# A change to a kernel

A Trainium2 kernel in raw Bass. Each change is traced through the code before it is run; then its result is given, and at the end why.

## The inputs

From the reference program:

~~~python
kernel_name = 'mk_gnn_preln_d4_gnn_r8_636a00'
~~~

The reference program's inputs, by name, type and shape:

~~~text
x: float32 [6250, 128]
src: int32 [106250]
dst: int32 [106250]
edge_attr3_4x1: float32 [106250, 4, 1]
edge_type_64: int32 [106250]
edge_weight1: float32 [106250, 1]
L0_gnn_W_self0: float32 [128, 128]
L0_gnn_W_neigh0: float32 [128, 128]
L0_gnn_b0: float32 [128]
L0_gnn_W_self1: float32 [128, 128]
L0_gnn_W_neigh1: float32 [128, 128]
L0_gnn_b1: float32 [128]
L0_gnn_W_self2: float32 [128, 128]
L0_gnn_W_neigh2: float32 [128, 128]
L0_gnn_b2: float32 [128]
L1_gnn_coeffs_t: float32 [3]
L1_gnn_lin_weight: float32 [3, 128, 128]
L1_gnn_lin_bias: float32 [3, 128]
L1_gnn_att_src: float32 [3, 1, 4, 32]
L1_gnn_att_dst: float32 [3, 1, 4, 32]
L3_gnn_weight: float32 [16, 128, 128]
L3_gnn_w_comp: float32 [64, 16]
L3_gnn_h_bias: float32 [128]
L3_gnn_loop_weight: float32 [128, 128]
~~~

## The kernel

This version passes the check below. Parts that the changes do not touch are left out, as marked.

~~~python
from contextlib import ExitStack
import concourse.bass as bass
from concourse import mybir
F32 = mybir.dt.float32
BF16 = mybir.dt.bfloat16
I32 = mybir.dt.int32
ALU = mybir.AluOpType
ACT = mybir.ActivationFunctionType
AX = mybir.AxisListType.X
P = 128
NODES = 6250
FEAT = 128
HEADS = 4
HC = FEAT // HEADS
EDGES = 106250
RELS = 64
BASES = 16
COEFS = 3
BLOCKS = -(-NODES // P)
LAST = NODES - (BLOCKS - 1) * P
ROWS = BLOCKS * P
EP = P
EC = -(-EDGES // EP)
CT = 10
CU = 6
CHUNKS = -(-EC // (CT * CU)) * CU
CI = CHUNKS // CU
CB = CT * BLOCKS
EW = CHUNKS * CT
SU = 10
SI = -(-EC // SU)
SPARE = EP * EC - EDGES
LIVE = EC - SPARE
PART_RUNS = [(0, 112), (112, P - 1)]
UNROLL = 16
HALF = UNROLL // 2
MAX_TILES = (EDGES + BLOCKS * P) // P
TILES = -(-MAX_TILES // UNROLL) * UNROLL
ITERS = TILES // UNROLL
RING = 4
W = 8
AUX = FEAT + HEADS
GB = 7
GI = BLOCKS // GB
BIG = float(2.0 ** 100)
TINY = float(2.0 ** -126)
LN_EPS = 1e-5
SLOPE = 0.2
assert 0 <= SPARE < EC and CI * CU * CT == EW and EC <= EW and GB * GI == BLOCKS
assert TILES % 8 == 0 and TILES // 8 <= P and CB <= 512
SUMS = ["sage0 F", "sage1 F", "sage2 F", "gat F",
        "rk0 F", "rk0 R", "rk1 F", "rk1 R", "rk2 F", "rk2 R", "rk3 F", "rk3 R", "rel F"]
SCALED = SUMS[3:]
ROWS_NAMED = ["sage0 F", "rk0 F", "rk0 R", "rel F"]
QUAD = 4
QUADS = TILES // QUAD
QRING = 4
WINDOW = 8
WINDOWS = TILES // WINDOW
SLOTS = 9
SLOT_BANKS = 3
PAD_BLOCKS = 44
assert TILES % PAD_BLOCKS == 0 and PAD_BLOCKS < BLOCKS
SUM_WORDS = (BLOCKS + SLOTS - 1) * AUX
WHOLE = [(0, BLOCKS)]
SEVENTHS = [(n * GB, (n + 1) * GB) for n in range(GI)]
THIRDS = [(0, 17), (17, 33), (33, BLOCKS)]
TABLES = {"sage0": WHOLE, "sage1": SEVENTHS, "sage2": SEVENTHS, "gat": SEVENTHS, "peak": WHOLE,
          "rk0": WHOLE, "rk1": THIRDS, "rk2": THIRDS, "rk3": THIRDS}
PAUSES = {"sage0 F": 5, "sage1 F": 4, "sage2 F": 14, "peak F": SI - 23}
def gnn_kernel(nc, x, src, dst, edge_attr, edge_type, edge_weight, W_self0, W_neigh0, b0, W_self1,
               W_neigh1, b1, W_self2, W_neigh2, b2, coeffs, lin_weight, lin_bias, att_src, att_dst,
               rel_weight, w_comp, h_bias, loop_weight, out):
    with ExitStack() as ctx:
        def sb(name, shape, dt=F32):
            return ctx.enter_context(nc.sbuf_tensor(name, shape, dt))
        def sem(name):
            return ctx.enter_context(nc.semaphore(name))
        def dram(name, shape, dt=F32):
            return nc.dram_tensor(name, shape, dt, kind="Internal").ap()
# ... lines 81 to 89 left out
        X = sb("X", [P, BLOCKS, FEAT])
        H = sb("H", [P, BLOCKS, FEAT])
        work = sb("work", [P, 2 * SUM_WORDS])
        K = work[:, 0:BLOCKS * FEAT].rearrange("p (b f) -> p b f", f=FEAT)
        sums_flat = {"R": work[:, 0:SUM_WORDS], "F": work[:, SUM_WORDS:]}
        SUM_OF = {key: flat.rearrange("p (b f) -> p b f", f=AUX)[:, 0:BLOCKS, :] for key, flat in sums_flat.items()}
        ACC, ACC_R = SUM_OF["F"], SUM_OF["R"]
        lists = {"F": sb("list_F", [P, TILES, W]), "R": sb("list_R", [P, TILES, W])}
        rows_of_list = {"F": sb("rows_F", [P, TILES], I32), "R": sb("rows_R", [P, TILES], I32)}
        slot_of = {"F": sb("slot_F", [1, TILES], I32), "R": sb("slot_R", [1, TILES], I32)}
        rows = sb("rows", [P, UNROLL, AUX])
        onehot = sb("onehot", [P, UNROLL, P])
        iota_i = sb("iota_i", [P, P], I32)
        part_i = sb("part_i", [P, 1], I32)
        iota = sb("iota", [P, P])
# ... lines 105 to 107 left out
        ident = sb("ident", [P, P])
# ... lines 109 to 119 left out
        PEAK = sb("PEAK", [P, BLOCKS, HEADS])
        ADM = sb("ADM", [P, BLOCKS, 2 * HEADS])
        REC = sb("REC", [P, BLOCKS, HEADS])
# ... lines 123 to 139 left out
        PARTS = 3
        NV = PARTS * 2 * HEADS
        groups_bf = hflat[:, 0:2 * RING * P].bitcast(BF16)
        onehot4 = groups_bf[:, 0:2 * RING * P].rearrange("p (s t e) -> p s t e", s=2, t=RING)
        member4 = groups_bf[:, 2 * RING * P:].rearrange("p (s t e) -> p s t e", s=2, t=RING)
        at = 2 * RING * P
        ADM_PARTS = hflat[:, at:at + BLOCKS * NV // 2].bitcast(BF16).rearrange("p (b k h) -> p b k h", b=BLOCKS, k=PARTS)
# ... lines 147 to 152 left out
        W_REL = work[:, 0:RELS * FEAT]
        W_MIX = work[:, 2048:2048 + RELS * FEAT]
        K_LAST = work[:, 8704:8704 + BLOCKS * FEAT].rearrange("p (b f) -> p b f", f=FEAT)
        SQ = 4 * 512
        stage = lists["R"][:, :, :].rearrange("p t w -> p (t w)")[:, 0:3 * SQ].rearrange("p (s n) -> p s n", s=3)
        bases_sb = work[0:BASES, 2048 + RELS * FEAT:2048 + RELS * FEAT + 4096].rearrange("b (i o) -> b i o", o=32)
        def place(at, n, dt=F32, p=EP):
            v = work[0:p, at:at + n]
            return v if dt == F32 else v.bitcast(dt)
# ... lines 162 to 171 left out
        earlier, ones, zeros = (work[:, at:at + n // 2].bitcast(BF16) for at, n in ((EW * 15, P), (EW * 15 + 64, P), (EW * 15 + 128, 512)))
# ... lines 173 to 175 left out
        member_bf = work[0:EP, 850:850 + CU * CB // 2].bitcast(BF16).rearrange("p (s n) -> p s n", s=CU)
        rank_t = work[0:EP, 2330:2330 + CB]
        carry = work[:, 2830:2830 + BLOCKS]
# ... lines 179 to 186 left out
        tile_slot_i = work[:, 11516:11524].bitcast(I32)
        tile_cmp = work[:, 11100:11100 + 8 * BLOCKS].rearrange("p (t b) -> p t b", b=BLOCKS)
        ps = ctx.enter_context(nc.psum_tensor("ps", [P, 8, 512], F32))
        half_of = [ps[:, SLOT_BANKS * n:SLOT_BANKS * (n + 1), :] for n in range(2)]
        raw_blank = sem("raw_blank")
        spare_ready = sem("spare_ready")
        raw_loaded = sem("raw_loaded")
# ... lines 194 to 215 left out
        sums_clear = sem("sums_clear")
# ... lines 217 to 221 left out
        quad_summed = sem("quad_summed")
        window_summed = sem("window_summed")
        window_stored = sem("window_stored")
# ... lines 225 to 230 left out
        share_members = sem("share_members")
        rows_turned = sem("rows_turned")
# ... lines 233 to 259 left out
        written = sem("written")
        def quads_before(name):
            return QUADS * SUMS.index(name)
        def windows_before(name):
            return WINDOWS * SUMS.index(name)
        def quad_of_rows(q):
            return rows[:, q % QRING * QUAD:(q % QRING + 1) * QUAD, :].rearrange("p t f -> p (t f)")
        def quad_there(name, q):
            return 16 * (1 if name == "gat F" else QUAD) * (q // QRING + 1)
        def table_at(eng, name):
            eng.wait_ge(table_written, 16 * parts_through(name))
        def parts_through(name):
            names = list(TABLES)
            return sum(len(TABLES[other]) for other in names[:names.index(name) + 1])
        def blocks_of_tiles(engine, t):
            _, values = nc.values_load_multi_w_load_instructions(
                block_of[0:1, t:t + UNROLL], engines=(engine,), min_val=0, max_val=BLOCKS - 1,
                skip_runtime_bounds_check_because="each is a count of BLOCKS - 1 comparisons")
            return values
        def blocks_of_body(engine, i):
            _, values = nc.values_load_multi_w_load_instructions(
                block_of[0:1, bass.ds(i * UNROLL, UNROLL)], engines=(engine,), min_val=0, max_val=BLOCKS - 1,
                skip_runtime_bounds_check_because="each is a count of BLOCKS - 1 comparisons")
            return values
        def firsts_of(engine, key, w, n):
            _, values = nc.values_load_multi_w_load_instructions(
                slot_of[key][0:1, w * WINDOW:(w + n) * WINDOW].rearrange("o (w j) -> o w j", j=WINDOW)[:, :, 0], engines=(engine,),
                min_val=0, max_val=(BLOCKS - 1) * AUX,
                skip_runtime_bounds_check_because="each is AUX times a count of BLOCKS - 1 comparisons")
            return values
        def slots_of(engine, key, w):
            _, values = nc.values_load_multi_w_load_instructions(
                slot_of[key][0:1, w * WINDOW + 1:(w + 1) * WINDOW], engines=(engine,),
                min_val=0, max_val=2 * 512 + AUX,
                skip_runtime_bounds_check_because="each block has a tile, so that eight tiles in a row are of eight blocks in a row at most")
            return values
# ... lines 296 to 318 left out
            def load_list(k, key):
                for q in range(SU):
                    sp.wait_ge(scattered[q], 16 * len(range(q, EC, SU)) * (k + 1))
                sp.dma_start(lists[key][:, :, :].rearrange("p t w -> p (t w)"),
                             list_dram[key][0:P * TILES, :].rearrange("(p t) w -> p (t w)", p=P)).then_inc(list_loaded, 16)
# ... lines 324 to 385 left out
            def scatter(key, c):
                pool.indirect_dma_start(out=list_dram[key], out_offset=bass.IndirectOffsetOnAxis(ap=to_row[key][:, c:c + 1], axis=0),
                                        in_=lists[key][0:EP, c, :], in_offset=None).then_inc(scattered[c % SU], 16)
# ... lines 389 to 395 left out
            def gathers(name, from_table):
                key, n0 = name[-1], quads_before(name)
                for q in range(QUADS):
                    if n0 + q >= QRING:
                        pool.wait_ge(quad_summed, n0 + q - QRING + 1)
                    for s in range(QUAD):
                        t = q * QUAD + s
                        pool.indirect_dma_start(out=rows[:, t % UNROLL, 0:FEAT], out_offset=None, in_=from_table,
                                                in_offset=bass.IndirectOffsetOnAxis(ap=rows_of_list[key][:, t:t + 1], axis=0)
                                                ).then_inc(quad_landed[name][q % QRING], 16)
            def peak_gathers():
                for q in range(QUADS):
                    if q >= QRING:
                        pool.wait_ge(spilled[q % QRING], 16 * (q // QRING))
                        pool.wait_ge(alphas_moved, q - QRING + 1)
                    for s in range(QUAD):
                        t = q * QUAD + s
                        pool.indirect_dma_start(out=rows[:, t % UNROLL, :], out_offset=None, in_=gat_table,
                                                in_offset=bass.IndirectOffsetOnAxis(ap=rows_of_list["F"][:, t:t + 1], axis=0)
                                                ).then_inc(peak_landed[q % QRING], 16)
# ... lines 416 to 438 left out
        def _(act):
# ... lines 440 to 447 left out
            for view, arr in loads:
                act.dma_start(view, arr).then_inc(weights_loaded, 16)
            act.sem_inc(shares_exp, 1)
            def store_window(key, w, m0, firsts):
                act.wait_ge(window_summed, m0 + w + 1)
                nc.scalar.copy(sums_flat[key][:, bass.ds(firsts[w % 10], SLOTS * AUX)].rearrange("p (k f) -> p k f", k=SLOT_BANKS),
                               half_of[w % 2][:, :, 0:SLOTS * AUX // SLOT_BANKS]).then_inc(window_stored, 1)
            def store_windows(name):
                key, m0 = name[-1], windows_before(name)
                for w in range(WINDOWS):
                    if w % 10 == 0:
                        firsts = firsts_of(mybir.EngineType.Activation, key, w, 10)
                    store_window(key, w, m0, firsts)
            def root_of(k):
                act.wait_ge(variance, k + 1)
                nc.scalar.sqrt(stat[:, 2, :], stat[:, 1, :]).then_inc(root, 1)
            def peak_pass():
                for q in range(QUADS):
                    act.wait_ge(alphas_moved, q + 1)
                    if q >= 2:
                        act.wait_ge(peak_summed, q - 1)
                    for t in range(q * QUAD, (q + 1) * QUAD):
                        for h in range(HEADS - 1):
                            ins = nc.scalar.mul(diag[:, t % (2 * QUAD), h, :], ident[:, :], share[:, t, h:h + 1])
                        ins.then_inc(diag_ready, 1)
            def share_and_sums():
                m0 = windows_before("gat F")
                for i in range(ITERS + 2):
                    for g in range(UNROLL // RING):
                        if i < ITERS:
                            act.wait_ge(rows_turned, i * (UNROLL // RING) + g + 3)
                            nc.scalar.copy(member4[:, g % 2, :, :].rearrange("p t e -> p (t e)"), ps[:, 7, :]).then_inc(turned_copied, 1)
                        if g == 0 and 1 <= i <= ITERS:
                            act.wait_ge(shares_raw, i)
                            nc.scalar.activation(share[:, (i - 1) * UNROLL:i * UNROLL, :], alpha16[:, 1, :, :], ACT.Exp).then_inc(shares_exp, 1)
                        if g % 2 and i >= 2:
                            w = (i - 2) * 2 + g // 2
                            if w % 10 == 0:
                                firsts = firsts_of(mybir.EngineType.Activation, "F", w, 10)
                            store_window("F", w, m0, firsts)
            def copy_turned(k):
                c = GI * k
                for g in range(GI):
                    act.wait_ge(dense_turned, c + g + 1)
                    if g >= 2:
                        act.wait_ge(dense_out, c + g - 1)
                    for n in range(2 if k < 3 else 1):
                        ins = nc.scalar.copy(turned[g % 2][n][:, :, :].rearrange("p g f -> p (g f)"),
                                             ps[:, 2 * n:2 * n + 2, :].rearrange("p k f -> p (k f)")[:, 0:GB * P])
                    ins.then_inc(dense_copied, 1)
# ... lines 498 to 506 left out
            share_and_sums()
            root_of(2)
            for k in range(4):
                for key in "FR":
                    store_windows(f"rk{k} {key}")
            root_of(3)
            for g in range(GI):
                act.wait_ge(dense_turned, GI * 4 + g + 1)
                nc.scalar.copy(H[:, g * GB:(g + 1) * GB, :].rearrange("p g f -> p (g f)"),
                               ps[:, g % 4 * 2:g % 4 * 2 + 2, :].rearrange("p k f -> p (k f)")[:, 0:GB * P]).then_inc(dense_copied, 1)
            store_windows("rel F")
        class Steps:
            def __init__(self, dve):
                self.dve, self.n, self.reg, self.per = dve, 0, None, 0
            def __call__(self, ins, wait=True):
                self.n += 1
                ins.then_inc(step, 1)
                if wait:
                    self.dve.wait_ge(step, self.n if self.reg is None else self.reg * self.per + (self.n - self.skipped))
            def enter(self, reg, per, start=0):
                self.reg, self.per, self.n0, self.skipped = reg, per, self.n, per * start
            def leave(self, trips):
                assert self.n - self.n0 == self.per, (self.n - self.n0, self.per)
                self.n = self.n0 + self.per * trips
                self.reg = None
        @block.vector
        def _(dve):
            v = nc.vector
            def move(into, of):
                return v.tensor_scalar(into, of, 1.0, None, ALU.mult)
            st = Steps(dve)
# ... lines 538 to 541 left out
            dve.wait_ge(iotas, 5)
            st(v.tensor_copy(iota[:, :], iota_i[:, :]), False)
            st(v.tensor_copy(iota_bf[:, :], iota_i[:, :]), False)
            st(v.tensor_copy(part[:, :], part_i[:, :]), False)
            st(v.tensor_copy(tile_no, tile_no_i))
            v.tensor_scalar(ident[:, :], iota[:, :], part[:, 0:1], None, ALU.is_equal).then_inc(consts, 1)
            v.tensor_scalar(earlier[:, :], iota[:, :], part[:, 0:1], None, ALU.is_gt).then_inc(consts, 1)
            v.memset(ones[:, :], 1.0).then_inc(consts, 1)
            v.memset(zeros[:, :], 0.0).then_inc(consts, 1)
# ... lines 551 to 555 left out
                st(v.tensor_copy(lists[key][:, :, 0], rows_of_list["F"][:, :]), False)
                if key == "F":
                    st(v.tensor_scalar(lists[key][:, :, 1], rows_of_list["F"][:, :], float(RELS), None, ALU.mult), False)
# ... lines 559 to 563 left out
            def blocks_of_nodes(key, near):
                st(v.tensor_scalar(key_t, near, 7, None, ALU.arith_shift_right))
                st(v.tensor_copy(hi_f[key], key_t))
# ... lines 567 to 581 left out
            def members(key, i, t, m0):
                dve.wait_ge(chunk_summed, i * CU + (m0 + t + 1))
                hi = hi_f[key][:, bass.ds(i * CU * CT + t * CT, CT)].unsqueeze(2).to_broadcast([EP, CT, BLOCKS])
                v.tensor_tensor(member_bf[:, t, :].rearrange("p (c b) -> p c b", b=BLOCKS), hi,
                                iota[0:EP, 0:BLOCKS].unsqueeze(1).to_broadcast([EP, CT, BLOCKS]),
                                ALU.is_equal).then_inc(chunk_members, 1)
            blocks_of_nodes("F", dst_i)
            for k, key in enumerate("FR"):
# ... lines 590 to 625 left out
                with dve.Fori(0, CI) as i:
# ... lines 627 to 629 left out
                    for t in range(CU):
                        dve.wait_ge(chunk_summed, i * CU + (m0 + t + 1 + CU))
                        rank3 = rank_t.rearrange("p (c b) -> p c b", b=BLOCKS)
                        st(v.tensor_tensor(rank3, ps[0:EP, t % 3, 0:CB].rearrange("p (c b) -> p c b", b=BLOCKS),
                                           carry[0:EP, :].unsqueeze(1).to_broadcast([EP, CT, BLOCKS]), ALU.add))
                        st(v.tensor_tensor(rank_t, rank_t, member_bf[:, t, :], ALU.mult))
                        st(v.tensor_reduce(pos_f[:, t * CT:(t + 1) * CT], rank3, AX, ALU.add), False)
                        v.tensor_tensor(carry, carry, ps[:, 3 + t % 3, 0:BLOCKS], ALU.add).then_inc(chunk_ranked, 1)
                        dve.wait_ge(chunk_ranked, i * CU + (k * CHUNKS + t + 1 + 2))
                    st(v.tensor_copy(key_n, pos_f))
# ... lines 640 to 660 left out
            def name_rows(key, word):
                if word == 1:
                    v.tensor_copy(rows_of_list[key][:, :], lists[key][:, :, 1]).then_inc(rows_named, 1)
                else:
                    v.tensor_copy(rows_of_list[key][:, :], lists[key][:, :, 0]).then_inc(rows_named, 1)
            def wide(a):
                return a.unsqueeze(2).to_broadcast([P, BLOCKS, FEAT])
            def heads(a):
                return a.rearrange("p b (h c) -> p (b h) c", c=HC)
            def over_heads(a):
                return a.rearrange("p b h -> p (b h)").unsqueeze(2).to_broadcast([P, BLOCKS * HEADS, HC])
            def norm_relu(k, K=K, parts=()):
# ... lines 673 to 680 left out
                for lo, hi in parts:
                    v.scalar_tensor_tensor(out=H[:, lo:hi, :], in0=H[:, lo:hi, :], scalar=0.0,
                                           in1=stat[:, 3, lo:hi].unsqueeze(2).to_broadcast([P, hi - lo, FEAT]), op0=ALU.max, op1=ALU.mult).then_inc(dense_in, 1)
                if parts:
                    return None
                return v.scalar_tensor_tensor(out=H[:, :, :], in0=H[:, :, :], scalar=0.0, in1=wide(stat[:, 3, :]), op0=ALU.max, op1=ALU.mult)
            def members_of_window(name, w):
                m0, L = windows_before(name), lists[name[-1]]
                if m0 + w >= 2:
                    dve.wait_ge(window_stored, m0 + w - 1)
                for q in (2 * w, 2 * w + 1):
                    slots = slice(q % QRING * QUAD, (q % QRING + 1) * QUAD)
                    v.tensor_tensor(onehot[:, slots, :], iota[:, :].unsqueeze(1).to_broadcast([P, QUAD, P]),
                                    L[:, q * QUAD:(q + 1) * QUAD, 2].unsqueeze(2).to_broadcast([P, QUAD, P]),
                                    ALU.is_equal).then_inc(quad_members, 1)
            def scale_quad(name, q, weights, aux):
                slots, tiles = slice(q % QRING * QUAD, (q % QRING + 1) * QUAD), slice(q * QUAD, (q + 1) * QUAD)
                dve.wait_ge(quad_landed[name][q % QRING], quad_there(name, q))
                if aux is not None:
                    st(move(rows[:, slots, FEAT:AUX], aux[:, tiles, :]), False)
                at = rows[:, slots, 0:FEAT]
                if weights is None:
                    v.tensor_tensor(at, at, lists[name[-1]][:, tiles, 7].unsqueeze(2).to_broadcast([P, QUAD, FEAT]), ALU.mult).then_inc(quad_scaled, 1)
                else:
                    at = at.rearrange("p t (h c) -> p t h c", c=HC)
                    v.tensor_tensor(at, at, weights[:, tiles, :].unsqueeze(3).to_broadcast([P, QUAD, HEADS, HC]), ALU.mult).then_inc(quad_scaled, 1)
            def sums_begin(name):
                v.memset(SUM_OF[name[-1]][:, 0, :], 0.0).then_inc(sums_clear, 1)
                members_of_window(name, 0)
            def sums_end(name):
                dve.wait_ge(window_stored, windows_before(name) + WINDOWS)
            def block_sums(name, weights=None, aux=None):
                sums_begin(name)
                for w in range(WINDOWS):
                    if name in SCALED:
                        scale_quad(name, 2 * w, weights, aux)
                    if w + 1 < WINDOWS:
                        members_of_window(name, w + 1)
                    if name in SCALED:
                        scale_quad(name, 2 * w + 1, weights, aux)
                sums_end(name)
            def dense(k):
                pair, c = k < 3, GI * k
                def mean_of(g):
                    blocks = slice(g * GB, (g + 1) * GB)
                    if g >= 2:
                        dve.wait_ge(dense_turned, c + g - 1)
                    v.tensor_tensor(means[g % 2][:, :, :], ACC[:, blocks, 0:FEAT],
                                    rdeg[:, blocks].unsqueeze(2).to_broadcast([P, GB, FEAT]), ALU.mult).then_inc(dense_in, 1)
                if pair:
                    mean_of(0)
                    mean_of(1)
                else:
                    dve.sem_inc(dense_in, GI)
                for g in range(GI):
                    dve.wait_ge(dense_out, c + g + 1)
                    hv, bank = H[:, g * GB:(g + 1) * GB, :], 4 + g % 2 * 2
                    done = v.tensor_tensor(hv, ps[:, bank:bank + 2, :].rearrange("p k f -> p (k f)")[:, 0:GB * P].rearrange("p (g f) -> p g f", f=FEAT),
                                           bias[:, k, :].unsqueeze(1).to_broadcast([P, GB, FEAT]), ALU.add)
                    done.then_inc(dense_read, 1)
                    if pair and g + 2 < GI:
                        mean_of(g + 2)
                    if k != 2:
                        dve.wait_ge(dense_read, c + g + 1)
                    if k < 2:
                        v.tensor_scalar(hv, hv, 0.0, None, ALU.max).then_inc(table_ready, 1)
                    elif not pair:
                        dve.sem_inc(table_ready, 1)
                dve.wait_ge(dense_read, c + GI)
            dve.wait_ge(x_loaded, 32)
            dve.wait_ge(blocks_written, 48)
            norm_relu(0, ACC[:, :, 0:FEAT]).then_inc(table_ready, 1)
            for g in range(FEAT // 8):
                dve.wait_ge(rel_mixed, g + 1)
                v.tensor_copy(W_MIX.rearrange("p (r o) -> p o r", o=FEAT)[:, g * 8:(g + 1) * 8, :],
                              ps[:, 6 + g % 2, :].rearrange("p (o r) -> p o r", r=RELS)).then_inc(rel_copied, 1)
            dve.wait_ge(list_loaded, 16)
            st(v.tensor_copy(rows_of_list["F"][:, :], lists["F"][:, :, 1]))
            v.tensor_scalar(rows_of_list["F"][:, :], rows_of_list["F"][:, :], 6, None, ALU.arith_shift_right).then_inc(rows_named, 1)
            st(v.memset(rows[:, :, FEAT:], 1.0), False)
            dve.wait_ge(rel_kept, 16)
            for k in range(3):
                block_sums(f"sage{k} F")
                if k == 0:
                    st(v.tensor_scalar(rdeg[:, :], ACC[:, :, FEAT], 1.0, None, ALU.max))
# ... lines 766 to 776 left out
            st(v.memset(ADM[:, :, HEADS:], -BIG))
            v.tensor_scalar(never, ident[:, :], -BIG, None, ALU.mult).then_inc(peak_consts, 1)
            dve.wait_ge(blocks_loaded, 48)
            def peak_largest(q, j, blk):
                dve.wait_ge(peak_read, q + 1)
                if q or j:
                    dve.wait_ge(peak_added, q * QUAD + j)
                at = ADM[:, bass.ds(blk, 1), HEADS:].rearrange("p b h -> p (b h)")
                v.tensor_tensor(at, at, peak4[:, q % 2, j * HEADS:(j + 1) * HEADS], ALU.max).then_inc(peak_added, 1)
            def peak_operands(q, between):
                slots, tiles = slice(q % 2 * QUAD, (q % 2 + 1) * QUAD), slice(q * QUAD, (q + 1) * QUAD)
                node = lists["F"][:, tiles, 2].unsqueeze(2).to_broadcast([P, QUAD, P])
# ... lines 789 to 799 left out
            def peaks_of(q):
                dve.wait_ge(peak_summed, q + 1)
                v.tensor_reduce(peak4[:, q % 2, :], ps[:, q % 2 * QUAD:(q % 2 + 1) * QUAD, :].rearrange("p k (h e) -> p (k h) e", h=HEADS),
                                AX, ALU.max).then_inc(peak_read, 1)
# ... lines 804 to 806 left out
                def between(j):
                    if q >= 2:
                        peak_largest(q - 2, j, blk[(q - 2) % QRING * QUAD + j])
# ... lines 810 to 819 left out
            table_at(dve, "peak")
            st(v.tensor_tensor(PEAK[:, :, :], ADM[:, :, HEADS:], ADM[:, :, 0:HEADS], ALU.add))
            st(v.scalar_tensor_tensor(out=ADM[:, :, HEADS:], in0=PEAK[:, :, :], scalar=SLOPE, in1=PEAK[:, :, :], op0=ALU.mult, op1=ALU.max))
            st(v.tensor_copy(ident_bf, ident[:, :]), False)
            st(v.tensor_copy(ADM_PARTS[:, :, 0, :], ADM[:, :, :]))
            st(v.tensor_tensor(adm_rest, ADM[:, :, :], ADM_PARTS[:, :, 0, :], ALU.subtract))
            st(v.tensor_copy(ADM_PARTS[:, :, 1, :], adm_rest))
            st(v.tensor_tensor(adm_rest, adm_rest, ADM_PARTS[:, :, 1, :], ALU.subtract))
            st(v.tensor_copy(ADM_PARTS[:, :, 2, :], adm_rest))
            def members_of(i, g):
                dve.wait_ge(rows_turned, i * (UNROLL // RING) + g + 1)
                v.tensor_tensor(onehot4[:, g % 2, :, :], iota[:, :].unsqueeze(1).to_broadcast([P, RING, P]),
                                lists["F"][:, i * UNROLL + g * RING:i * UNROLL + (g + 1) * RING, 2].unsqueeze(2).to_broadcast([P, RING, P]),
                                ALU.is_equal).then_inc(share_members, 1)
            def exponents(i):
                dve.wait_ge(fetched, i + 1)
                v.tensor_copy(parts16.rearrange("p t k h -> p (t k h)"), ps[:, 6, 0:UNROLL * NV]).then_inc(fetch_read, 1)
                dve.wait_ge(fetch_read, i + 2)
                st(v.tensor_tensor(adm16, parts16[:, :, 2, :], parts16[:, :, 1, :], ALU.add))
                st(v.tensor_tensor(adm16, adm16, parts16[:, :, 0, :], ALU.add))
                dve.wait_ge(shares_exp, i + 1)
                st(v.tensor_tensor(alpha16[:, 0, :, :], share[:, i * UNROLL:(i + 1) * UNROLL, :], adm16[:, :, 0:HEADS], ALU.add))
                st(v.scalar_tensor_tensor(out=alpha16[:, 1, :, :], in0=alpha16[:, 0, :, :], scalar=SLOPE, in1=alpha16[:, 0, :, :], op0=ALU.mult, op1=ALU.max))
                st(v.tensor_tensor(alpha16[:, 1, :, :], alpha16[:, 1, :, :], adm16[:, :, HEADS:], ALU.subtract))
                v.tensor_scalar(alpha16[:, 1, :, :], alpha16[:, 1, :, :], 0.0, None, ALU.min).then_inc(shares_raw, 1)
# ... lines 845 to 867 left out
            v.tensor_scalar(H[:, BLOCKS - 1, :], H[:, BLOCKS - 1, :], valid[:, 0:1], None, ALU.mult).then_inc(table_ready, 1)
            dve.wait_ge(table_ready, parts_through("rk0"))
            st(v.tensor_tensor(X[:, :, :], X[:, :, :], H[:, :, :], ALU.add))
            for k in range(4):
                if k:
                    table_at(dve, f"rk{k}")
                for key in "FR":
                    if k == 0 and key == "R":
                        dve.wait_ge(list_loaded, 32)
                        name_rows("R", 0)
                    attr = lists[key][:, :, 3:3 + HEADS]
                    block_sums(f"rk{k} {key}", weights=attr, aux=attr if k == 0 else None)
                n = AUX if k == 0 else FEAT
                for lo, hi in THIRDS:
                    A, count = ACC[:, lo:hi, 0:FEAT], hi - lo
                    st(v.tensor_tensor(ACC[:, lo:hi, 0:n], ACC[:, lo:hi, 0:n], ACC_R[:, lo:hi, 0:n], ALU.add))
                    if k == 0:
                        st(v.tensor_scalar(REC[:, lo:hi, :], ACC[:, lo:hi, FEAT:AUX], TINY, None, ALU.max))
                        st(v.reciprocal(REC[:, lo:hi, :], REC[:, lo:hi, :]))
# ... lines 887 to 890 left out
                    if k < 3:
                        v.tensor_tensor(A, A, H[:, lo:hi, :], ALU.add).then_inc(table_ready, 1)
                    else:
                        st(v.tensor_tensor(X[:, lo:hi, :], X[:, lo:hi, :], A, ALU.add))
# ... lines 895 to 900 left out
            for u in range(4):
                dve.wait_ge(rel_product, u + 1)
                if u == 3:
                    dve.wait_ge(rel_written[0], 16)
                v.tensor_copy(stage[:, u % 3, :], ps[:, 4 * (u % 2):4 * (u % 2) + 4, :].rearrange("p k f -> p (k f)")).then_inc(rel_staged, 1)
            def three_blocks(i, last):
                for n in range(12):
                    dve.wait_ge(rel_product, i * 12 + (5 + n))
                    dve.wait_ge(rel_written[(n + 1) % 3], i * 64 + 16 * ((4 + n) // 3))
                    v.tensor_copy(stage[:, (n + 1) % 3, :], ps[:, 4 * (n % 2):4 * (n % 2) + 4, :].rearrange("p k f -> p (k f)")).then_inc(rel_staged, 1)
                    if n % 4 == 3 and not last:
                        move(held[:, n // 4, :], H[:, bass.ds(i * 3 + (4 + n // 4), 1), :].rearrange("p b f -> p (b f)")).then_inc(block_held, 1)
            with dve.Fori(0, (BLOCKS - 1) // 3 - 1) as i:
                three_blocks(i, False)
            three_blocks((BLOCKS - 1) // 3 - 1, True)
            dve.wait_ge(rel_staged, 4 * BLOCKS)
            for g in range(GI):
                dve.wait_ge(dense_out, GI * 4 + g + 1)
                bank = g % 4 * 2
                v.tensor_tensor(H[:, g * GB:(g + 1) * GB, :], ps[:, bank:bank + 2, :].rearrange("p k f -> p (k f)")[:, 0:GB * P].rearrange("p (g f) -> p g f", f=FEAT),
                                bias[:, 4, :].unsqueeze(1).to_broadcast([P, GB, FEAT]), ALU.add).then_inc(loop_added, 1)
            dve.wait_ge(loop_added, GI)
            block_sums("rel F")
            for lo, hi in THIRDS:
                A, xv = ACC[:, lo:hi, 0:FEAT], X[:, lo:hi, :]
                st(v.tensor_tensor(A, A, H[:, lo:hi, :], ALU.add))
                v.scalar_tensor_tensor(out=xv, in0=A, scalar=0.0, in1=xv, op0=ALU.max, op1=ALU.add).then_inc(result_ready, 1)
        @block.tensor
        def _(pe):
# ... lines 930 to 933 left out
            for k in range(2):
                mm(ps[:, 6, 0:CB], ones[0:EP, :], zeros[0:EP, 0:CB], start=True, stop=False)
                with pe.Fori(0, CI) as i:
                    for t in range(CU):
                        pe.wait_ge(chunk_members, i * CU + (2 * k * CHUNKS + t + 1))
                        mm(ps[:, 6, 0:CB], ones[0:EP, :], member_bf[:, t, :], start=False, stop=False, skip_group_check=True).then_inc(chunk_summed, 1)
                mm(ps[:, 6, 0:CB], ones[0:EP, :], zeros[0:EP, 0:CB], start=False, stop=True).then_inc(counts_closed, 1)
                with pe.Fori(0, CI) as i:
                    for t in range(CU):
# ... lines 943 to 955 left out
            pe.wait_ge(gat_mixed, 4)
            tr(ps[:, 7, 0:FEAT], mean[:, 0, :], ident[:, :]).then_inc(gat_turned, 1)
            for g in range(FEAT // 8):
                pe.wait_ge(bases_loaded, 16 * (g // 4 + 1))
# ... lines 960 to 964 left out
            def sum_quad(name, w, second, width, offsets):
                key, n0, m0 = name[-1], quads_before(name), windows_before(name)
                half = half_of[w % 2].rearrange("p k f -> p (k f)")
                if not second:
                    if w % 2 == 0:
                        offsets["firsts"] = firsts_of(mybir.EngineType.PE, key, w, 2)
                    offsets["slots"] = slots_of(mybir.EngineType.PE, key, w)
                    cleared = SLOTS * AUX // SLOT_BANKS
# ... lines 973 to 976 left out
                if name in SCALED:
                    pe.wait_ge(quad_scaled, n0 - quads_before(SCALED[0]) + q + 1)
                else:
                    pe.wait_ge(quad_members, n0 + q + 1)
                    pe.wait_ge(quad_landed[name][q % QRING], quad_there(name, q))
                for j in range(second * QUAD, (second + 1) * QUAD):
                    s = (w * WINDOW + j) % UNROLL
                    into = half[:, 0:width] if j == 0 else half[:, bass.ds(offsets["slots"][j - 1], width)]
                    ins = mm(into, onehot[:, s, :], rows[:, s, 0:width], start=False, stop=True, skip_group_check=True)
                ins.then_inc(quad_summed, 1)
                if second:
                    if m0 + w:
                        pe.wait_ge(window_stored, m0 + w)
                    mm(half[:, 0:width], ident[:, :], sums_flat[key][:, bass.ds(offsets["firsts"][w % 2], width)],
                       start=False, stop=True, skip_group_check=True).then_inc(window_summed, 1)
            def block_sums(name, width=FEAT):
                offsets = {}
                pe.wait_ge(sums_clear, SUMS.index(name) + 1)
                for w in range(WINDOWS):
                    for second in range(2):
                        sum_quad(name, w, second, width, offsets)
            def turn(dst_bank, of, j):
                return tr(ps[:, dst_bank + j // 4, (j % 4) * P:(j % 4 + 1) * P], of, ident[:, :])
            def dense(k):
                pair, c = k < 3, GI * k
                for g in range(GI + 1):
                    if g < GI:
                        pe.wait_ge(dense_in, c + g + 1)
                        if g >= 1:
                            pe.wait_ge(dense_copied, c + g)
                        for j in range(GB):
                            ins = turn(0, H[:, g * GB + j, :], j)
                            if pair:
                                ins = turn(2, means[g % 2][:, j, :], j)
                        ins.then_inc(dense_turned, 1)
                    if g >= 1:
                        m = g - 1
                        pe.wait_ge(dense_copied, c + m + 1)
                        if m >= 2:
                            pe.wait_ge(dense_read, c + m - 1)
                        for j in range(GB):
                            o = ps[:, 4 + m % 2 * 2 + j // 4, (j % 4) * P:(j % 4 + 1) * P]
                            ins = mm(o, turned[m % 2][0][:, j, :], w_pair[:, 2 * k, :] if pair else w_gat[:, :], start=True, stop=not pair)
                            if pair:
                                ins = mm(o, turned[m % 2][1][:, j, :], w_pair[:, 2 * k + 1, :], start=False, stop=True)
                        ins.then_inc(dense_out, 1)
# ... lines 1023 to 1077 left out
            def product(n, slot):
                q = n % 4
                for c in range(4):
                    ins = mm(ps[:, 4 * (n % 2) + c, :], held[:, slot, :],
                             W_REL[:, (4 * q + c) * 512:(4 * q + c + 1) * 512], start=True, stop=True)
                ins.then_inc(rel_product, 1)
# ... lines 1084 to 1103 left out
_INS = ["x", "src", "dst", "edge_attr3_4x1", "edge_type_64", "edge_weight1", "L0_gnn_W_self0", "L0_gnn_W_neigh0", "L0_gnn_b0",
# ... lines 1105 to 1107 left out
def kernel(**inputs):
# ... lines 1109 to 1114 left out
    for name in _INS:
        a = _np.ascontiguousarray(inputs[name])
        arrays[f"in_{name}_dram"] = a
        args.append(nc.dram_tensor(f"in_{name}_dram", a.shape, _mybir.dt.from_np(a.dtype), kind="ExternalInput").ap())
    args.append(nc.dram_tensor("out_0_dram", (NODES, FEAT), _mybir.dt.float32, kind="ExternalOutput").ap())
# ... lines 1120 to 1123 left out
~~~

## The check

Each version is built for the chip and then run in the instruction-level simulator with its race detector on. The run must end, and the outputs must be finite and agree with the reference within bounds. A version can fail by a data race, a semaphore race, a deadlock, NaN or inf, wrong values, a read of memory that it has not written, or a refusal by the build. The simulator fills memory that was never written with NaN and refuses most reads of bytes that still belong to an earlier tile. The race detector takes semaphore waits and drains, with what follows from them, as order. Queue order serves between TensorE's matmuls and transposes, except in the row-tile case below; on another engine it does not order a compute instruction's write after an earlier compute instruction's read, whatever the distance. It also counts as data races, when nothing orders them, two engines on one PSUM bank and 32-partition quadrant, reads included; two matmuls from different row tiles of one tiling mode into one bank and quadrant; and two Pool instructions in which different Q7 cores both read or both write the same 16 partitions, the cores being counted from each operand's start partition. A wait on an engine's compute instruction covers its earlier compute instructions. Most reads of SBUF or PSUM bytes last written under another tensor's name are refused, padding included.

## Change 1, to the kernel above

~~~diff
--- before.py
+++ after.py
@@ -91,9 +91,8 @@
         H = sb("H", [P, BLOCKS, FEAT])
         work = sb("work", [P, 2 * SUM_WORDS])
         K = work[:, 0:BLOCKS * FEAT].rearrange("p (b f) -> p b f", f=FEAT)
-        sums_flat = {"R": work[:, 0:SUM_WORDS], "F": work[:, SUM_WORDS:]}
-        SUM_OF = {key: flat.rearrange("p (b f) -> p b f", f=AUX)[:, 0:BLOCKS, :] for key, flat in sums_flat.items()}
-        ACC, ACC_R = SUM_OF["F"], SUM_OF["R"]
+        sums_flat = work[:, SUM_WORDS:]
+        ACC = sums_flat.rearrange("p (b f) -> p b f", f=AUX)[:, 0:BLOCKS, :]
         lists = {"F": sb("list_F", [P, TILES, W]), "R": sb("list_R", [P, TILES, W])}
         rows_of_list = {"F": sb("rows_F", [P, TILES], I32), "R": sb("rows_R", [P, TILES], I32)}
         slot_of = {"F": sb("slot_F", [1, TILES], I32), "R": sb("slot_R", [1, TILES], I32)}
@@ -187,6 +186,7 @@
         tile_slot_i = work[:, 11516:11524].bitcast(I32)
         tile_cmp = work[:, 11100:11100 + 8 * BLOCKS].rearrange("p (t b) -> p t b", b=BLOCKS)
         ps = ctx.enter_context(nc.psum_tensor("ps", [P, 8, 512], F32))
+        numbers_ps = ps[:, 7, 512 - P:512]
         half_of = [ps[:, SLOT_BANKS * n:SLOT_BANKS * (n + 1), :] for n in range(2)]
         raw_blank = sem("raw_blank")
         spare_ready = sem("spare_ready")
@@ -262,6 +262,10 @@
             return QUADS * SUMS.index(name)
         def windows_before(name):
             return WINDOWS * SUMS.index(name)
+        def adds(name):
+            return name.endswith(" R")
+        def products_before(name):
+            return WINDOWS * len([other for other in SUMS[:SUMS.index(name)] if not adds(other)])
         def quad_of_rows(q):
             return rows[:, q % QRING * QUAD:(q % QRING + 1) * QUAD, :].rearrange("p t f -> p (t f)")
         def quad_there(name, q):
@@ -448,16 +452,16 @@
             for view, arr in loads:
                 act.dma_start(view, arr).then_inc(weights_loaded, 16)
             act.sem_inc(shares_exp, 1)
-            def store_window(key, w, m0, firsts):
+            def store_window(w, m0, firsts):
                 act.wait_ge(window_summed, m0 + w + 1)
-                nc.scalar.copy(sums_flat[key][:, bass.ds(firsts[w % 10], SLOTS * AUX)].rearrange("p (k f) -> p k f", k=SLOT_BANKS),
+                nc.scalar.copy(sums_flat[:, bass.ds(firsts[w % 10], SLOTS * AUX)].rearrange("p (k f) -> p k f", k=SLOT_BANKS),
                                half_of[w % 2][:, :, 0:SLOTS * AUX // SLOT_BANKS]).then_inc(window_stored, 1)
             def store_windows(name):
-                key, m0 = name[-1], windows_before(name)
+                key, m0 = name[-1], products_before(name)
                 for w in range(WINDOWS):
                     if w % 10 == 0:
                         firsts = firsts_of(mybir.EngineType.Activation, key, w, 10)
-                    store_window(key, w, m0, firsts)
+                    store_window(w, m0, firsts)
             def root_of(k):
                 act.wait_ge(variance, k + 1)
                 nc.scalar.sqrt(stat[:, 2, :], stat[:, 1, :]).then_inc(root, 1)
@@ -471,7 +475,7 @@
                             ins = nc.scalar.mul(diag[:, t % (2 * QUAD), h, :], ident[:, :], share[:, t, h:h + 1])
                         ins.then_inc(diag_ready, 1)
             def share_and_sums():
-                m0 = windows_before("gat F")
+                m0 = products_before("gat F")
                 for i in range(ITERS + 2):
                     for g in range(UNROLL // RING):
                         if i < ITERS:
@@ -484,7 +488,7 @@
                             w = (i - 2) * 2 + g // 2
                             if w % 10 == 0:
                                 firsts = firsts_of(mybir.EngineType.Activation, "F", w, 10)
-                            store_window("F", w, m0, firsts)
+                            store_window(w, m0, firsts)
             def copy_turned(k):
                 c = GI * k
                 for g in range(GI):
@@ -507,8 +511,7 @@
             share_and_sums()
             root_of(2)
             for k in range(4):
-                for key in "FR":
-                    store_windows(f"rk{k} {key}")
+                store_windows(f"rk{k} F")
             root_of(3)
             for g in range(GI):
                 act.wait_ge(dense_turned, GI * 4 + g + 1)
@@ -542,6 +545,7 @@
             dve.wait_ge(iotas, 5)
             st(v.tensor_copy(iota[:, :], iota_i[:, :]), False)
             st(v.tensor_copy(iota_bf[:, :], iota_i[:, :]), False)
+            st(v.tensor_copy(numbers_ps, iota_i[:, :]), False)
             st(v.tensor_copy(part[:, :], part_i[:, :]), False)
             st(v.tensor_copy(tile_no, tile_no_i))
             v.tensor_scalar(ident[:, :], iota[:, :], part[:, 0:1], None, ALU.is_equal).then_inc(consts, 1)
@@ -583,7 +587,7 @@
                 dve.wait_ge(chunk_summed, i * CU + (m0 + t + 1))
                 hi = hi_f[key][:, bass.ds(i * CU * CT + t * CT, CT)].unsqueeze(2).to_broadcast([EP, CT, BLOCKS])
                 v.tensor_tensor(member_bf[:, t, :].rearrange("p (c b) -> p c b", b=BLOCKS), hi,
-                                iota[0:EP, 0:BLOCKS].unsqueeze(1).to_broadcast([EP, CT, BLOCKS]),
+                                numbers_ps[0:EP, 0:BLOCKS].unsqueeze(1).to_broadcast([EP, CT, BLOCKS]),
                                 ALU.is_equal).then_inc(chunk_members, 1)
             blocks_of_nodes("F", dst_i)
             for k, key in enumerate("FR"):
@@ -630,9 +634,10 @@
                     for t in range(CU):
                         dve.wait_ge(chunk_summed, i * CU + (m0 + t + 1 + CU))
                         rank3 = rank_t.rearrange("p (c b) -> p c b", b=BLOCKS)
-                        st(v.tensor_tensor(rank3, ps[0:EP, t % 3, 0:CB].rearrange("p (c b) -> p c b", b=BLOCKS),
-                                           carry[0:EP, :].unsqueeze(1).to_broadcast([EP, CT, BLOCKS]), ALU.add))
-                        st(v.tensor_tensor(rank_t, rank_t, member_bf[:, t, :], ALU.mult))
+                        ahead = ps[0:EP, t % 3, 0:CB]
+                        ahead3 = ahead.rearrange("p (c b) -> p c b", b=BLOCKS)
+                        st(v.tensor_tensor(ahead3, ahead3, carry[0:EP, :].unsqueeze(1).to_broadcast([EP, CT, BLOCKS]), ALU.add))
+                        st(v.tensor_tensor(rank_t, ahead, member_bf[:, t, :], ALU.mult))
                         st(v.tensor_reduce(pos_f[:, t * CT:(t + 1) * CT], rank3, AX, ALU.add), False)
                         v.tensor_tensor(carry, carry, ps[:, 3 + t % 3, 0:BLOCKS], ALU.add).then_inc(chunk_ranked, 1)
                         dve.wait_ge(chunk_ranked, i * CU + (k * CHUNKS + t + 1 + 2))
@@ -686,11 +691,12 @@
                 return v.scalar_tensor_tensor(out=H[:, :, :], in0=H[:, :, :], scalar=0.0, in1=wide(stat[:, 3, :]), op0=ALU.max, op1=ALU.mult)
             def members_of_window(name, w):
                 m0, L = windows_before(name), lists[name[-1]]
+                numbers = iota[:, :] if name == "gat F" else numbers_ps
                 if m0 + w >= 2:
                     dve.wait_ge(window_stored, m0 + w - 1)
                 for q in (2 * w, 2 * w + 1):
                     slots = slice(q % QRING * QUAD, (q % QRING + 1) * QUAD)
-                    v.tensor_tensor(onehot[:, slots, :], iota[:, :].unsqueeze(1).to_broadcast([P, QUAD, P]),
+                    v.tensor_tensor(onehot[:, slots, :], numbers.unsqueeze(1).to_broadcast([P, QUAD, P]),
                                     L[:, q * QUAD:(q + 1) * QUAD, 2].unsqueeze(2).to_broadcast([P, QUAD, P]),
                                     ALU.is_equal).then_inc(quad_members, 1)
             def scale_quad(name, q, weights, aux):
@@ -705,19 +711,34 @@
                     at = at.rearrange("p t (h c) -> p t h c", c=HC)
                     v.tensor_tensor(at, at, weights[:, tiles, :].unsqueeze(3).to_broadcast([P, QUAD, HEADS, HC]), ALU.mult).then_inc(quad_scaled, 1)
             def sums_begin(name):
-                v.memset(SUM_OF[name[-1]][:, 0, :], 0.0).then_inc(sums_clear, 1)
+                if adds(name):
+                    dve.sem_inc(sums_clear, 1)
+                else:
+                    v.memset(ACC[:, 0, :], 0.0).then_inc(sums_clear, 1)
                 members_of_window(name, 0)
+            def add_window(name, w, firsts):
+                dve.wait_ge(quad_summed, quads_before(name) + 2 * w + 2)
+                if windows_before(name) + w:
+                    dve.wait_ge(window_stored, windows_before(name) + w)
+                into = sums_flat[:, bass.ds(firsts[w % 10], SLOTS * AUX)].rearrange("p (k f) -> p k f", k=SLOT_BANKS)
+                v.tensor_tensor(into, half_of[w % 2][:, :, 0:SLOTS * AUX // SLOT_BANKS], into, ALU.add).then_inc(window_stored, 1)
             def sums_end(name):
                 dve.wait_ge(window_stored, windows_before(name) + WINDOWS)
             def block_sums(name, weights=None, aux=None):
                 sums_begin(name)
                 for w in range(WINDOWS):
+                    if adds(name) and w % 10 == 1:
+                        firsts = firsts_of(mybir.EngineType.DVE, name[-1], w - 1, 10)
                     if name in SCALED:
                         scale_quad(name, 2 * w, weights, aux)
+                    if adds(name) and w:
+                        add_window(name, w - 1, firsts)
                     if w + 1 < WINDOWS:
                         members_of_window(name, w + 1)
                     if name in SCALED:
                         scale_quad(name, 2 * w + 1, weights, aux)
+                if adds(name):
+                    add_window(name, WINDOWS - 1, firsts)
                 sums_end(name)
             def dense(k):
                 pair, c = k < 3, GI * k
@@ -759,6 +780,7 @@
             v.tensor_scalar(rows_of_list["F"][:, :], rows_of_list["F"][:, :], 6, None, ALU.arith_shift_right).then_inc(rows_named, 1)
             st(v.memset(rows[:, :, FEAT:], 1.0), False)
             dve.wait_ge(rel_kept, 16)
+            st(v.tensor_copy(numbers_ps, iota[:, :]))
             for k in range(3):
                 block_sums(f"sage{k} F")
                 if k == 0:
@@ -868,6 +890,8 @@
             v.tensor_scalar(H[:, BLOCKS - 1, :], H[:, BLOCKS - 1, :], valid[:, 0:1], None, ALU.mult).then_inc(table_ready, 1)
             dve.wait_ge(table_ready, parts_through("rk0"))
             st(v.tensor_tensor(X[:, :, :], X[:, :, :], H[:, :, :], ALU.add))
+            st(v.memset(sums_flat[:, BLOCKS * AUX:], 0.0))
+            st(v.tensor_copy(numbers_ps, iota[:, :]))
             for k in range(4):
                 if k:
                     table_at(dve, f"rk{k}")
@@ -877,10 +901,8 @@
                         name_rows("R", 0)
                     attr = lists[key][:, :, 3:3 + HEADS]
                     block_sums(f"rk{k} {key}", weights=attr, aux=attr if k == 0 else None)
-                n = AUX if k == 0 else FEAT
                 for lo, hi in THIRDS:
                     A, count = ACC[:, lo:hi, 0:FEAT], hi - lo
-                    st(v.tensor_tensor(ACC[:, lo:hi, 0:n], ACC[:, lo:hi, 0:n], ACC_R[:, lo:hi, 0:n], ALU.add))
                     if k == 0:
                         st(v.tensor_scalar(REC[:, lo:hi, :], ACC[:, lo:hi, FEAT:AUX], TINY, None, ALU.max))
                         st(v.reciprocal(REC[:, lo:hi, :], REC[:, lo:hi, :]))
@@ -920,6 +942,7 @@
                 v.tensor_tensor(H[:, g * GB:(g + 1) * GB, :], ps[:, bank:bank + 2, :].rearrange("p k f -> p (k f)")[:, 0:GB * P].rearrange("p (g f) -> p g f", f=FEAT),
                                 bias[:, 4, :].unsqueeze(1).to_broadcast([P, GB, FEAT]), ALU.add).then_inc(loop_added, 1)
             dve.wait_ge(loop_added, GI)
+            st(v.tensor_copy(numbers_ps, iota[:, :]))
             block_sums("rel F")
             for lo, hi in THIRDS:
                 A, xv = ACC[:, lo:hi, 0:FEAT], X[:, lo:hi, :]
@@ -966,7 +989,9 @@
                 key, n0, m0 = name[-1], quads_before(name), windows_before(name)
                 half = half_of[w % 2].rearrange("p k f -> p (k f)")
                 if not second:
-                    if w % 2 == 0:
+                    if adds(name):
+                        pe.wait_ge(window_stored, m0 + w - 1)
+                    elif w % 2 == 0:
                         offsets["firsts"] = firsts_of(mybir.EngineType.PE, key, w, 2)
                     offsets["slots"] = slots_of(mybir.EngineType.PE, key, w)
                     cleared = SLOTS * AUX // SLOT_BANKS
@@ -984,10 +1009,10 @@
                     into = half[:, 0:width] if j == 0 else half[:, bass.ds(offsets["slots"][j - 1], width)]
                     ins = mm(into, onehot[:, s, :], rows[:, s, 0:width], start=False, stop=True, skip_group_check=True)
                 ins.then_inc(quad_summed, 1)
-                if second:
+                if second and not adds(name):
                     if m0 + w:
                         pe.wait_ge(window_stored, m0 + w)
-                    mm(half[:, 0:width], ident[:, :], sums_flat[key][:, bass.ds(offsets["firsts"][w % 2], width)],
+                    mm(half[:, 0:width], ident[:, :], sums_flat[:, bass.ds(offsets["firsts"][w % 2], width)],
                        start=False, stop=True, skip_group_check=True).then_inc(window_summed, 1)
             def block_sums(name, width=FEAT):
                 offsets = {}
~~~

### Trace

**1. The hunks in order.**
- `sums_flat` becomes the upper half of `work`; `ACC_R` is removed.
- `numbers_ps` is new: PSUM bank 7, columns 384..511.
- `adds` and `products_before` are new and give the base for `window_summed`.
- ScalarE `store_window` uses the new base and stores only F names.
- VectorE fills `numbers_ps` four times; `members` and `members_of_window` read it, except for "gat F".
- The rank sum is written in place into PSUM banks 0..2 (`ahead3`).
- For R names `sums_begin` only increments; the new `add_window` adds a PSUM half into `sums_flat` and increments `window_stored`.
- The tail of `sums_flat` is zeroed before the rk loop; the add of `ACC_R` is removed.
- TensorE `sum_quad` waits on `window_stored` for R names and skips the carry matmul.

**2. Sizes.** BLOCKS = 49, MAX_TILES = 112522 // 128 = 879, TILES = 880, WINDOWS = 110, QUADS = 220. SUM_WORDS = 57 × 132 = 7524. A window spans 1188 words, and the last start is 48 × 132 = 6336, ending at 7524, which is inside. `firsts_of` at `w % 10 == 1` loads windows 0..9 at w = 1 and 100..109 at w = 101. `add_window(name, w - 1, …)` at w = 10 uses index 9 of the first load. The final call uses index 9 of the last load.

**3. Does `window_summed` still count right?** Only `if second and not adds(name)` increments it. For "rk1 F", `products_before` counts five names, giving 550. TensorE has made 550 increments by then, so ScalarE's first wait is for 551. For "gat F" both bases are 330.

**4. Is `window_stored` ordered with two incrementers?** For "rk0 R", m0 = 550. VectorE passes `sums_end("rk0 F")` at 550 before its first increment, to 551. ScalarE's next increment needs `window_summed` ≥ 551. That follows TensorE's `pe.wait_ge(window_stored, m0 + w)` at 660 in "rk1 F", so the two runs of increments do not interleave.

**5. Can the R pass deadlock?** VectorE order at w = 1 is: scale quad 2, add window 0, members of window 2, scale quad 3.
- Scaling quad 2 needs its gather, which waits for `quad_summed` of quad n0 − 2, already done.
- Adding window 0 needs `quad_summed` ≥ n0 + 2; quads 0 and 1 were scaled at w = 0.
- Members of window 2 wait for 550 + 2 − 1 = 551, given by the add just issued.
- TensorE window 2 waits for 551, window 55 for 604 and window 109 for 658. Each value comes from the add of window w − 2, issued at trip w − 1.

No cycle forms.

**6. PSUM halves.** The add of window w reads `half_of[w % 2]` after `quad_summed` ≥ n0 + 2w + 2. TensorE meanwhile writes the other three banks. It returns to this half only after `pe.wait_ge(window_stored, m0 + w - 1)`. At the start of "rk1 F", window 0 follows `sums_clear`, whose memset follows `sums_end` at 660, so both halves are free. Overlapping adds into `sums_flat` are chained by `dve.wait_ge(window_stored, windows_before(name) + w)`.

**7. Values of the R adds.** Each window adds its partial sums at its own first block, so no carry is needed. Unused slots add whatever the clearing lines leave, and those lines of `sum_quad` are left out. The copy in the passing F path already stores all 396 columns per bank. For k = 0 `aux` is added over the full AUX width. For k > 0 the aux columns, block 0's included, come from the F stores.

**8. Is the tail written before VectorE reads it?** `into` can reach words 6468..7523. `st(v.memset(sums_flat[:, BLOCKS * AUX:], 0.0))` writes them under `work`, with a wait. ScalarE's "gat F" stores ended at `sums_end`, in left-out lines. Later F stores rewrite the tail with PSUM values.

**9. Operand legality.** The Trainium skill, PSUM — Partial Sum Buffer, allows one PSUM tensor input per VectorE instruction and only 4-byte writes into PSUM. `members`, `members_of_window`, both rank lines and `add_window` each have one PSUM input. `numbers_ps` and `ahead3` are float32. The in-place add has identical input and output patterns.

**10. Does writing `ahead3` race with TensorE's next write to that bank?** The reads of the bank were already on VectorE at this place. The write is followed by an `st` wait and precedes the `chunk_ranked` increment, and a wait on that instruction covers earlier ones. The matmul flags for banks 0..2 are in left-out lines.

**11. Who else touches bank 7 while `numbers_ps` is live?**
- First fill: it is issued without a wait, but `st(v.tensor_copy(tile_no, tile_no_i))` waits and covers it. Counting uses banks 0..6 in the printed lines.
- `tr(ps[:, 7, 0:FEAT], …)` follows `pe.wait_ge(gat_mixed, 4)`. It writes other columns of the same bank and quadrants, so it must be ordered after the `members` reads. In TensorE's queue it stands after both counting loops, which waited on `chunk_members` for the members they consume. Extra `members` calls at the loop's tail would be in left-out lines.
- Second fill: it follows the last `dve.wait_ge(rel_mixed, g + 1)`, which covers the transpose and the bank 6/7 matmuls. The reader behind `gat_turned` is left out; no printed ScalarE line reads bank 7 before `share_and_sums`.

**12. Does `dense` overwrite the numbers between sage passes?** Odd m writes banks 6 and 7 at `4 + m % 2 * 2 + j // 4`. With GB = 7, j = 4, 5, 6 cover bank 7 columns 0..383, and columns 384..511 stay intact. `start=True` clears bits over the bank and leaves the data, as the same skill page states. These matmuls follow `dense_in`, incremented by VectorE after the members reads. The next members read follows `dve.wait_ge(dense_read, c + GI)`, after `dense_out`.

**13. Third and fourth fills.** The peak and share passes overwrite bank 7, and "gat F" reads `iota` instead. ScalarE's last bank-7 copy is at i = ITERS − 1, before its stores at i = ITERS + 1; waiting for `window_stored` at 440 covers it. The rk passes use only banks 0..5. Before "rel F", ScalarE's copy for g = 3 reads banks 6 and 7. VectorE's fill follows the `dense_out` waits up to g = 6 and `loop_added`. VectorE's own g = 3 add already reads those banks after `dense_out`; the TensorE lines that link it to `dense_copied` are left out.

**14. Removed waits.** The removed `ACC_R` add carried an `st` wait; `sums_end` now covers the last add. New `st` calls in printed lines lie outside `Fori` bodies, and the rank loop keeps its count.

**15. Weighing.** No printed line yields a certain fault. The riskiest new access is `add_window` reading a PSUM half against TensorE's next clearing, closed by `pe.wait_ge(window_stored, m0 + w - 1)`. The remaining doubt is a bank-7 conflict around the fills. The forecast is a pass.

Verdict before the run: it passes the check (chance of passing: 77 in 100).

### Result

The version passed the check. It also gave the right result on a Trainium2 chip.

## Why change 1 passed

A near version failed with a data race:

~~~text
PsumBankConflict: PSUM bank conflict (core 0): PE WRITE(ps) and the earlier DVE READ(ps) both use PSUM bank 6, partitions 0-31, and nothing orders them: the earlier instruction is DVE instruction #4003 and engine PE is only synchronized with DVE instructions through #4001.
Prior Instruction I-72611 : DVE TensorTensor wait:S[rows_turned]>=3 out=[dt.bfloat16@H_set:[[12544, 128], [1, 512]]] in=[dt.float32@ps_set+3456:[[4096, 128], [0, 4], [1, 128]], dt.float32@list_F_set+66:[[7040, 128], [8, 4], [0, 128]]] op=AluOpType.is_equal  update:S[share_members]++1
[cut]
~~~

From that version to this one:

~~~diff
--- before.py
+++ after.py
@@ -187,5 +187,4 @@
         tile_cmp = work[:, 11100:11100 + 8 * BLOCKS].rearrange("p (t b) -> p t b", b=BLOCKS)
         ps = ctx.enter_context(nc.psum_tensor("ps", [P, 8, 512], F32))
-        numbers_of = {"gat F": ps[:, 6, 512 - P:512]}
         numbers_ps = ps[:, 7, 512 - P:512]
         half_of = [ps[:, SLOT_BANKS * n:SLOT_BANKS * (n + 1), :] for n in range(2)]
@@ -693,5 +692,5 @@
             def members_of_window(name, w):
                 m0, L = windows_before(name), lists[name[-1]]
-                numbers = numbers_of.get(name, numbers_ps)
+                numbers = iota[:, :] if name == "gat F" else numbers_ps
                 if m0 + w >= 2:
                     dve.wait_ge(window_stored, m0 + w - 1)
@@ -844,5 +843,4 @@
             st(v.tensor_tensor(PEAK[:, :, :], ADM[:, :, HEADS:], ADM[:, :, 0:HEADS], ALU.add))
             st(v.scalar_tensor_tensor(out=ADM[:, :, HEADS:], in0=PEAK[:, :, :], scalar=SLOPE, in1=PEAK[:, :, :], op0=ALU.mult, op1=ALU.max))
-            st(v.tensor_copy(numbers_of["gat F"], iota[:, :]), False)
             st(v.tensor_copy(ident_bf, ident[:, :]), False)
             st(v.tensor_copy(ADM_PARTS[:, :, 0, :], ADM[:, :, :]))
@@ -853,5 +851,5 @@
             def members_of(i, g):
                 dve.wait_ge(rows_turned, i * (UNROLL // RING) + g + 1)
-                v.tensor_tensor(onehot4[:, g % 2, :, :], numbers_of["gat F"].unsqueeze(1).to_broadcast([P, RING, P]),
+                v.tensor_tensor(onehot4[:, g % 2, :, :], iota[:, :].unsqueeze(1).to_broadcast([P, RING, P]),
                                 lists["F"][:, i * UNROLL + g * RING:i * UNROLL + (g + 1) * RING, 2].unsqueeze(2).to_broadcast([P, RING, P]),
                                 ALU.is_equal).then_inc(share_members, 1)
~~~

The tightest place is PSUM bank 7, where VectorE now reads a constant beside TensorE's writes; the near version read one in bank 6 too. The rule comes from the check and from the Trainium skill, PSUM — Partial Sum Buffer: two engines on one bank and quadrant collide even at disjoint columns, so only waits and drains, with what follows from them, order them.

In the sage passes `dense` writes bank 7 columns 0..383 only after `pe.wait_ge(dense_in, c + g + 1)`, and `numbers_ps` (384..511) survives. In the share pass neither bank is quiet: ScalarE copies `ps[:, 7, :]` whole, and `exponents` reads `ps[:, 6, 0:UNROLL * NV]`. The line `numbers = iota[:, :] if name == "gat F" else numbers_ps`, with `members_of` still reading `iota[:, :]`, keeps the one-hot builds in SBUF there.

The near version read `numbers_of["gat F"]` in `members_of`. Its message names I-72611, which increments `share_members` and reads `ps_set+3456`: 6 × 512 + 384, bank 6. TensorE was synchronized only through #4001, the read being #4003. The write is likely the one that fills `ps[:, 6, 0:UNROLL * NV]`, 16 × 24 = 384 columns, disjoint from the numbers; its lines are left out. In this version the printed bank-6 read of that pass increments `fetch_read`. Message and skill page agree.

The trace in hindsight. The forecast was right. Steps 11 to 13 decided it: they kept `numbers_ps` apart from TensorE's bank-7 writes and noted that "gat F" reads `iota`. Step 13 did not look at bank 6 in the share pass, where the near version failed (this version keeps no constant there), and step 15 ranked `add_window` above the constant's bank.

Steps 7, 8, 10, 11 and 13 rested on left-out lines: the clearing in `sum_quad`, `sums_end` of "gat F", the matmul flags for banks 0..2, the reader behind `gat_turned`, and the link to `dense_copied`. The check found no bank-7 conflict around the four fills and the values agreed, which closes those doubts for these inputs; the chip run also gave the right result.

To carry over. When a constant moves from SBUF into spare columns of a PSUM bank, list every TensorE write and ScalarE access to that bank in each pass that reads it, and find the wait that orders each pair; disjoint columns give no protection.
